# A change to a kernel

A Trainium2 kernel in raw Bass for eight cores. Each change is traced through the code before it is run; then its result is given, and at the end why.

## The inputs

From the reference program:

~~~python
kernel_name = 'mk_dlrm_tower_d1_rec_r8_9a5cf5'
~~~

The reference program's inputs, by name, type and shape, before any split over the cores:

~~~text
dense_ctx: float32 [512, 16]
ids: int32 [512, 48]
tbl_0: float32 [125000, 32]
tbl_1: float32 [1250, 32]
tbl_2: float32 [1000, 32]
tbl_3: float32 [1000, 32]
tbl_4: float32 [125000, 32]
tbl_5: float32 [1250, 32]
tbl_6: float32 [1250, 32]
tbl_7: float32 [1250, 32]
tbl_8: float32 [1250, 32]
tbl_9: float32 [12500, 32]
tbl_10: float32 [1000, 32]
tbl_11: float32 [1250, 32]
tbl_12: float32 [1250, 32]
tbl_13: float32 [1250, 32]
tbl_14: float32 [1000, 32]
tbl_15: float32 [12500, 32]
tbl_16: float32 [12500, 32]
tbl_17: float32 [125000, 32]
tbl_18: float32 [1000, 32]
tbl_19: float32 [12500, 32]
tbl_20: float32 [125000, 32]
tbl_21: float32 [125000, 32]
tbl_22: float32 [12500, 32]
tbl_23: float32 [1250, 32]
tbl_24: float32 [1000, 32]
tbl_25: float32 [1000, 32]
tbl_26: float32 [1000, 32]
tbl_27: float32 [12500, 32]
tbl_28: float32 [1000, 32]
tbl_29: float32 [12500, 32]
tbl_30: float32 [1250, 32]
tbl_31: float32 [125000, 32]
tbl_32: float32 [1250, 32]
tbl_33: float32 [12500, 32]
tbl_34: float32 [1250, 32]
tbl_35: float32 [1000, 32]
tbl_36: float32 [1250, 32]
tbl_37: float32 [12500, 32]
tbl_38: float32 [1250, 32]
tbl_39: float32 [1250, 32]
tbl_40: float32 [1000, 32]
tbl_41: float32 [1000, 32]
tbl_42: float32 [12500, 32]
tbl_43: float32 [1000, 32]
tbl_44: float32 [12500, 32]
tbl_45: float32 [1000, 32]
tbl_46: float32 [1250, 32]
tbl_47: float32 [1000, 32]
W_top1: float32 [208, 512]
b_top1: float32 [512]
W_top2: float32 [512, 256]
b_top2: float32 [256]
W_top3: float32 [256, 1]
L0_rec_W0: float32 [2304, 128]
L0_rec_b0: float32 [128]
L0_rec_W1: float32 [3072, 128]
L0_rec_b1: float32 [128]
~~~

## The kernel

This version passes the check below.

~~~python
from collections import namedtuple
from contextlib import ExitStack
import numpy as np
import concourse.bass as bass
from concourse import mybir
F32 = mybir.dt.float32
F32R = mybir.dt.float32r
F16 = mybir.dt.float16
I32 = mybir.dt.int32
ALU = mybir.AluOpType
ACT = mybir.ActivationFunctionType
AX_X = mybir.AxisListType.X
CORES = 8
NF, K = 48, 32
BATCH = 512 // CORES
C0, HID = 128, 64
N = 512
TB = N // K
TILES = BATCH // TB
NB = 6
NG = 16
NJ1 = HID // NG
NFB = NF // NB
HALF = N // 2
N1, N2, ND = 512, 256, 16
M1, M2 = N1 // 128, N2 // 128
O_ROW = 64
LANES0 = O_ROW + NF
X0_ROWS = [slice(0, O_ROW), slice(O_ROW, LANES0)]
GATHERS0 = TB // 2
QUARTER = HALF // 2
FPG = 128 // TB
GATHERS = NF // FPG
IDS = GATHERS0 + (TILES - 1) * GATHERS
XLO = 64
XROWS = XLO + NF
COVER = [
    [[4, 5, 6, 7, 8, 9, 10, 11, 16, 17, 34, 35, 40, 41, 46, 47],
     [0, 1, 2, 3, 22, 23, 24, 25, 26, 27, 28, 29, 36, 37, 38, 39]],
    [[10, 11, 12, 13, 14, 15, 16, 17, 18, 19, 20, 21, 22, 23, 32, 38],
     [6, 7, 8, 9, 28, 29, 30, 31, 33, 34, 35, 36, 37, 39, 40, 41]],
    [[16, 17, 28, 29, 30, 31, 32, 33, 34, 35, 42, 43, 44, 45, 46, 47],
     [0, 1, 2, 3, 4, 5, 12, 13, 14, 15, 18, 19, 20, 21, 22, 23]],
    [[4, 5, 16, 17, 18, 19, 22, 23, 28, 29, 36, 37, 38, 39, 40, 41],
     [0, 1, 2, 3, 20, 21, 24, 25, 26, 27, 42, 43, 44, 45, 46, 47]],
    [[2, 4, 5, 10, 11, 12, 23, 25, 28, 29, 30, 31, 32, 33, 34, 35],
     [0, 6, 7, 8, 9, 13, 14, 15, 16, 17, 22, 24, 26, 27, 40, 41]],
    [[10, 11, 18, 19, 20, 21, 22, 23, 34, 35, 42, 43, 44, 45, 46, 47],
     [0, 1, 2, 3, 4, 5, 12, 14, 17, 30, 31, 32, 33, 38, 40, 41]],
    [[10, 11, 12, 13, 14, 15, 16, 17, 28, 29, 34, 35, 40, 41, 46, 47],
     [4, 5, 24, 25, 26, 27, 30, 31, 32, 33, 36, 37, 38, 39, 42, 43]],
    [[6, 7, 8, 9, 10, 11, 22, 23, 24, 25, 26, 27, 28, 29, 46, 47],
     [0, 1, 2, 3, 4, 5, 36, 37, 38, 39, 40, 41, 42, 43, 44, 45]],
]
NI0 = (NB, 4)
CH0, CH1 = sum(NI0), NB * NJ1
SEL_A1, SEL_A0, SEL_B = 0, NJ1, NJ1 + 2
NSEL = SEL_B + NB
W_LOTS = [[slice(0, NB), slice(NB, CH0)], [slice(NB * j, NB * (j + 1)) for j in range(NJ1)]]
B_PARTS = [(0, 3), (3, NB)]
WARM_UP = 11
Step = namedtuple("Step", "q layer tile j half D P F")
def make_steps():
    plan = [
        (0, 0, 0, 0, 2, 0, 4), (0, 0, 1, 0, 2, 0, 2), (0, 0, 0, 1, 0, 3, 3), (0, 0, 1, 1, 0, 2, 2),
        (1, 0, 0, 0, 0, 3, 3), (1, 0, 1, 0, 0, 3, 3), (1, 0, 0, 1, 0, 3, 3), (1, 0, 1, 1, 0, 3, 3),
    ]
    layer_1 = [
        [None, None, (1, 3, 2), (1, 3, 2)],
        [(1, 3, 2), (1, 3, 2), (2, 3, 1), (1, 3, 2)],
        [(0, 4, 2), (1, 4, 1), (2, 3, 1), (0, 4, 2)],
        [(0, 4, 2), (1, 4, 1), (2, 3, 1), (2, 2, 2)],
    ]
    layer_0 = [(1, 3, 2), (1, 2, 1)]
    plan += [(0, 1, j, None, *layer_0[j]) for j in range(2)]
    plan += [(1, 0, j, None, *layer_1[0][j]) for j in range(2, NJ1)]
    for t in range(1, TILES):
        if t < TILES - 1:
            plan += [(0, t + 1, j, None, *layer_0[j]) for j in range(2)]
        plan += [(1, t, j, None, *layer_1[t][j]) for j in range(NJ1)]
    return [Step(q, *p) for q, p in enumerate(plan)]
STEPS = make_steps()
for _s in STEPS:
    assert _s.F >= 1 and _s.D + _s.P + _s.F == (NB if _s.layer else NI0[_s.j])
assert not STEPS[0].P
D_MOST, P_MOST, F_MOST = 2, 4, 2
DEPTH = 3
B_SLOTS = 3
GATHERS_FIRST = 3
GATHER_AFTER = (2, 3, 3, 6, 8, 9, 10, 11, 12)
assert GATHERS_FIRST + len(GATHER_AFTER) == (TILES - 2) * GATHERS
SPLIT_LOTS = [[slice(lot.start, lot.stop - min(s.F for s in STEPS if (s.layer, s.j) == (layer, j)))
               for j, lot in enumerate(lots)] for layer, lots in enumerate(W_LOTS)]
def find(layer, tile, j, half=None):
    return next(s for s in STEPS if (s.layer, s.tile, s.j) == (layer, tile, j) and s.half in (None, half))
def before(kind, q):
    return sum({"D": s.D, "P": s.P, "F": s.F}[kind] for s in STEPS[:max(q, 0)])
def steps_with(kind, q):
    return sum({"D": s.D, "P": s.P}[kind] > 0 for s in STEPS[:max(q + 1, 0)])
def lots_of(count):
    return [slice(i, min(i + 2, count)) for i in range(0, count, 2)]
def product_lots(s):
    return lots_of(s.P) if s.P == P_MOST else [slice(0, s.P)]
def cols(s):
    return (0, N) if s.half is None else (s.half * HALF, HALF)
def closes(s):
    return s.j == (NJ1 - 1 if s.layer else len(NI0) - 1)
A_DEPTH = 3
MAKE = {s.q: (s.q - A_DEPTH, 0) for s in STEPS}
MAKE[find(0, 0, 1, 1).q] = (0, 2)
MAKE[find(1, 0, 0, 0).q] = (find(0, 0, 0, 1).q, 5)
MAKE[find(1, 0, 0, 1).q] = (find(1, 0, 0, 0).q, 5)
MAKE[find(0, 1, 0).q] = (find(1, 0, 0, 1).q, 2)
for _t in range(1, TILES):
    for _s in (find(0, _t, 0), find(1, _t, 0)):
        MAKE[_s.q] = max(MAKE[_s.q], (_s.q - A_DEPTH, 4))
for _s in STEPS[A_DEPTH + 1:]:
    MAKE[_s.q] = max(MAKE[_s.q], MAKE[_s.q - 1])
RELU_0_AFTER = {t: find(0, t, 1).q + 2 for t in range(1, TILES)}
RELU_1_AFTER = [find(1, t, NJ1 - 1).q + 2 for t in range(TILES - 1)]
SPLIT_K_IN = {t: find(0, t, 1).q + 3 for t in range(1, TILES)}
SPLIT_X_AFTER = {t: (find(1, 0, 0, 0) if t == 1 else STEPS[find(0, t, 0).q - 3]) for t in range(1, TILES)}
def pair_lanes():
    rows = np.full((2, CH0, 128), -1)
    done = set()
    for j in range(2):
        for i in range(NI0[j]):
            for big_f in range(len(COVER)):
                for lane, g in enumerate(COVER[big_f][j]):
                    f = NB * big_f + i
                    if (min(f, g), max(f, g)) in done:
                        continue
                    done.add((min(f, g), max(f, g)))
                    rows[0, NB * j + i, NFB * lane + big_f] = f * NF + g
                    if f != g:
                        rows[1, NB * j + i, NFB * lane + big_f] = g * NF + f
    assert len(done) == NF * (NF + 1) // 2
    return rows
def selections():
    a0 = np.zeros((128, 2, 128), np.float32)
    a1 = np.zeros((128, NJ1, 128), np.float32)
    b = np.zeros((128, NB, 128), np.float32)
    for lane in range(128):
        big_g, big_f = divmod(lane, NFB)
        for j in range(2):
            g = COVER[big_f][j][big_g]
            a0[[g, XLO + g], j, lane] = 1
        for j in range(NJ1):
            a1[[NJ1 * big_g + j, HID + NJ1 * big_g + j], j, lane] = 1
        for i in range(NB):
            b[[NB * big_f + i, O_ROW + NB * big_f + i], i, lane] = 1
    return np.concatenate([a1, a0, b], axis=1).reshape(128, -1).astype(np.float16)
def tower_kernel(nc, tables, ids, select, w0_fg, w0_gf, w1, bias, dense_t, wt1, bt1, wt2, bt2, wt3, y):
    with ExitStack() as ctx:
        def sb(name, shape, dt):
            return ctx.enter_context(nc.sbuf_tensor(name, shape, dt))
        def bank(name):
            return ctx.enter_context(nc.psum_tensor(name, [128, N], F32))
        def sem(name):
            return ctx.enter_context(nc.semaphore(name))
        ids_and_bases = sb("ids_and_bases", [128, 2, IDS], I32)
        rows = sb("rows", [128, IDS], I32)
        x0 = sb("x0", [128, HALF], F32)
        gathered = sb("gathered", [128, TILES - 1, GATHERS * K], F32)
        x_raw = sb("x_raw", [NF, 2, N], F32)
        x_dram = [nc.dram_tensor(f"x_{t}", (GATHERS, FPG, TB, K), F32, kind="Internal").ap() for t in range(TILES)]
        x_stack = sb("x_stack", [128, 2, N], F32R)
        k_stack = sb("k_stack", [128, 2, N], F32R)
        sel = sb("sel", [128, SEL_B, 128], F32R)
        B = sb("B", [128, B_SLOTS, NB, N], F32)
        at = (nc.sbuf_base + 31) // 32 * 32
        c_p = sb("c_p", [128, DEPTH, P_MOST * N], F32)
        lo_p = nc.alloc_sbuf_tensor_at("lo_p", [128, DEPTH, P_MOST * N], F32R, offset=at)
        c_f = sb("c_f", [128, DEPTH, F_MOST * N], F32)
        hi_p = sb("hi_p", [128, DEPTH, P_MOST * N], F32R)
        hi_d = sb("hi_d", [128, DEPTH, D_MOST * N], F32R)
        lo_d = sb("lo_d", [128, DEPTH, D_MOST * N], F32R)
        w_full = [sb("w0_full", [128, CH0, C0], F32), sb("w1_full", [128, CH1, C0], F32)]
        w_hi = [sb("w0_hi", [128, CH0, C0], F32R), sb("w1_hi", [128, CH1, C0], F32R)]
        w_lo = [sb("w0_lo", [128, CH0, C0], F32R), sb("w1_lo", [128, CH1, C0], F32R)]
        biases = sb("biases", [128, 2 + M1 + M2], F32)
        r1 = sb("r1", [128, N], F32)
        s0 = sb("s0", [128, BATCH], F32)
        s1 = sb("s1", [128, BATCH], F32)
        wt1_sb = w_full[0][:].rearrange("p c n -> p (c n)")[:, 0:2 * N1].rearrange("p (c n) -> p c n", c=2)
        wt2_sb = sb("wt2_sb", [128, M1, N2], F32)
        wt3_sb = sb("wt3_sb", [128, M2], F32)
        h1 = sb("h1", [128, M1, BATCH], F32)
        h2 = sb("h2", [128, M2, BATCH], F32)
        y_sb = sb("y_sb", [1, BATCH], F32)
        flat_p = c_p[:].rearrange("p a n -> p (a n)")
        sel_raw = flat_p[:, 0:NSEL * 64].bitcast(F16).rearrange("p (s l) -> p s l", s=NSEL)
        gf_raw = flat_p[:, NSEL * 64:NSEL * 64 + CH0 * C0].rearrange("p (s l) -> p s l", s=CH0)
        x0_parts = hi_p[:, 0, 0:4 * HALF].rearrange("p (t h n) -> p t h n", t=2, h=2)
        sel_b0 = hi_p[:, 0, 4 * HALF:4 * HALF + NB * 128].rearrange("p (s l) -> p s l", s=NB)
        z0 = [bank("z0_even"), bank("z0_odd")]
        z1 = bank("z1")
        A = [bank(f"A_{i}") for i in range(A_DEPTH)]
        c_d = [bank("c_d_even"), bank("c_d_odd")]
        b_banks = [A[2], z0[1], z1]
        last = STEPS[-1].q
        h1_banks = [A[(last - 1) % A_DEPTH], A[(last - 2) % A_DEPTH], z1, z0[1]]
        h2_banks = [A[last % A_DEPTH], c_d[0]]
        y_bank = c_d[1]
        def sums_of(s):
            c, n = cols(s)
            if s.layer and s.tile == TILES - 1:
                return [(z[:, 0:HALF], slice(half * HALF, (half + 1) * HALF)) for half, z in enumerate((z0[1], z0[0]))]
            if s.layer:
                return [(z1[:, c:c + n], slice(0, n))]
            return [(z0[s.half if s.tile == 0 else (s.tile + 1) % 2][:, c:c + n], slice(0, n))]
        def part(buffer, s, count, depth=DEPTH):
            n = cols(s)[1]
            return buffer[:, s.q % depth, 0:count * n].rearrange("p (c n) -> p c n", n=n)
        ids_in = sem("ids_in")
        sel_in = sem("sel_in")
        w0_in = [sem(f"w0_in_{j}") for j in range(2)]
        w1_in = [sem(f"w1_in_{j}") for j in range(NJ1)]
        bias_in = sem("bias_in")
        mlp_in = sem("mlp_in")
        dense_in = sem("dense_in")
        rows_ready = sem("rows_ready")
        x0_in = [sem(f"x0_in_{half}") for half in range(2)]
        x0_hi = sem("x0_hi")
        x0_lo = sem("x0_lo")
        b0_psum = sem("b0_psum")
        b0_ready = sem("b0_ready")
        gather_done = [sem(f"gather_done_{t}") for t in range(TILES)]
        x_hi = sem("x_hi")
        x_lo = sem("x_lo")
        x_raw_out = [sem(f"x_raw_out_{t}") for t in range(TILES)]
        x_in = [sem(f"x_in_{t}") for t in range(TILES)]
        B_in = [[sem(f"B_in_{t}_{p}") for p in range(len(B_PARTS))] for t in range(TILES)]
        zeroed = sem("zeroed")
        x0_zeroed = sem("x0_zeroed")
        sel_b0_ready = sem("sel_b0_ready")
        sel_ready = sem("sel_ready")
        w0_summed = sem("w0_summed")
        w_hi_ready = [sem("w0_hi_ready"), sem("w1_hi_ready")]
        w_lo_ready = [sem("w0_lo_ready"), sem("w1_lo_ready")]
        A_ready = sem("A_ready")
        prod_d = sem("prod_d")
        prod_p = sem("prod_p")
        prod_f = sem("prod_f")
        hi_d_ready = sem("hi_d_ready")
        hi_p_ready = sem("hi_p_ready")
        lo_d_ready = sem("lo_d_ready")
        lo_p_ready = sem("lo_p_ready")
        used_f = sem("used_f")
        used_d = sem("used_d")
        used_p = sem("used_p")
        half_summed = sem("half_summed")
        relu0 = sem("relu0")
        relu1 = sem("relu1")
        k_hi = sem("k_hi")
        k_lo = sem("k_lo")
        sum0 = sem("sum0")
        sum1 = sem("sum1")
        h1_psum = sem("h1_psum")
        h1_ready = [sem("h1_ready_act"), sem("h1_ready_dve")]
        h2_psum = sem("h2_psum")
        h2_ready = [sem("h2_ready_act"), sem("h2_ready_dve")]
        y_psum = sem("y_psum")
        y_ready = sem("y_ready")
        y_out = sem("y_out")
        block = ctx.enter_context(nc.Block())
        def relus_before(tile, half=None):
            return (half or 0) if tile == 0 else tile + 1
        def wait_summed(eng, s):
            assert s.P or s.D
            if s.P:
                eng.wait_ge(used_p, steps_with("P", s.q))
            else:
                eng.wait_ge(used_d, steps_with("D", s.q))
        def wait_f_free(eng, s):
            if s.q >= DEPTH:
                eng.wait_ge(used_f, s.q - DEPTH + 1)
        def wait_d_free(eng, s):
            if steps_with("D", s.q - DEPTH):
                eng.wait_ge(used_d, steps_with("D", s.q - DEPTH))
        def wait_p_free(eng, s):
            if steps_with("P", s.q - DEPTH):
                eng.wait_ge(used_p, steps_with("P", s.q - DEPTH))
        @block.sync
        def _(sp):
            sp.dma_start(ids_and_bases[:], ids.rearrange("p (h i) -> p h i", h=2)).then_inc(ids_in, 16)
            sp.dma_start(sel_raw, select.rearrange("p (s l) -> p s l", s=NSEL)).then_inc(sel_in, 16)
            for j, lot in enumerate(W_LOTS[0]):
                sp.dma_start(w_full[0][:, lot, :], w0_fg[:, lot, :]).then_inc(w0_in[j], 16)
                sp.dma_start(gf_raw[:, lot, :], w0_gf[:, lot, :]).then_inc(w0_in[j], 16)
            sp.dma_start(biases[:, 0:2], bias).then_inc(bias_in, 16)
            for j, lot in enumerate(W_LOTS[1]):
                if j in (1, 2):
                    sp.wait_ge(x0_in[j - 1], 16 * (GATHERS0 // 2))
                sp.dma_start(w_full[1][:, lot, :], w1[:, lot, :]).then_inc(w1_in[j], 16)
            def send_x(t):
                sp.wait_ge(gather_done[t], 16 * GATHERS)
                sp.dma_start(x_dram[t].rearrange("j f b k -> (f b) j k"),
                             gathered[:, t - 1, :].rearrange("p (j k) -> p j k", k=K)).then_inc(x_raw_out[t], 16)
            def load_raw(t):
                sp.wait_ge(x_raw_out[t], 16)
                if t >= 3:
                    sp.wait_ge(x_lo, t - 2)
                sp.dma_start(x_raw[:, t % 2, :], x_dram[t].rearrange("j f b k -> (j f) (b k)")).then_inc(x_in[t], 16)
            def load_B(t, p):
                lo, hi = B_PARTS[p]
                if t >= B_SLOTS:
                    sp.wait_ge(prod_f, find(1, t - B_SLOTS, NJ1 - 1).q + 1)
                sp.dma_start(B[:, t % B_SLOTS, lo:hi, :], x_dram[t].rearrange("j f b k -> (j f) (b k)")
                             .rearrange("(o F i) n -> o F i n", i=NB, o=1)[:, :, lo:hi, :]
                             .to_broadcast([NG, NFB, hi - lo, N])).then_inc(B_in[t][p], 16)
            def place(t):
                send_x(t)
                load_raw(t)
                load_B(t, 0)
                load_B(t, 1)
            place(1)
            sp.wait_ge(zeroed, 2)
            sp.dma_start(s0[0:ND, :], dense_t).then_inc(dense_in, 16)
            sp.dma_start(biases[:, 2:2 + M1], bt1).then_inc(mlp_in, 16)
            sp.dma_start(biases[:, 2 + M1:2 + M1 + M2], bt2).then_inc(mlp_in, 16)
            sp.dma_start(wt2_sb[:], wt2.rearrange("(c p) n -> p c n", p=128)).then_inc(mlp_in, 16)
            sp.dma_start(wt3_sb[:], wt3).then_inc(mlp_in, 16)
            for t in range(2, TILES):
                place(t)
            sp.wait_ge(used_f, find(0, TILES - 1, 1).q + 1)
            sp.dma_start(wt1_sb, wt1.rearrange("(c p) n -> p c n", p=128)).then_inc(mlp_in, 16)
            sp.wait_ge(y_ready, 1)
            sp.dma_start(y, y_sb[:]).then_inc(y_out, 16)
            sp.wait_ge(y_out, 16)
        @block.gpsimd
        def _(pool):
            pool.memset(x0_parts[0:O_ROW, :, :, QUARTER:].bitcast(F32), 0.0).then_inc(x0_zeroed, 1)
            pool.wait_ge(x0_zeroed, 1)
            pool.memset(x0_parts[O_ROW:, :, :, 0:QUARTER].bitcast(F32), 0.0).then_inc(x0_zeroed, 1)
            pool.wait_ge(x0_zeroed, 2)
            pool.wait_ge(ids_in, 16)
            pool.tensor_tensor(rows[:], ids_and_bases[:, 0, :], ids_and_bases[:, 1, :], ALU.add).then_inc(rows_ready, 1)
            pool.wait_ge(rows_ready, 1)
            for g in range(GATHERS0):
                pool.indirect_dma_start(x0[0:LANES0, g * K:(g + 1) * K], None, tables,
                                        bass.IndirectOffsetOnAxis(rows[0:LANES0, g:g + 1], 0)
                                        ).then_inc(x0_in[g // (GATHERS0 // 2)], 16)
            def gather(t, j):
                at = GATHERS0 + (t - 1) * GATHERS + j
                pool.indirect_dma_start(gathered[:, t - 1, j * K:(j + 1) * K], None, tables,
                                        bass.IndirectOffsetOnAxis(rows[:, at:at + 1], 0)
                                        ).then_inc(gather_done[t], 16)
            def lo_parts(s):
                for lot in lots_of(s.P):
                    pool.wait_ge(hi_p_ready, before("P", s.q) + lot.stop)
                    pool.tensor_tensor(part(lo_p, s, s.P)[:, lot, :], part(c_p, s, s.P)[:, lot, :],
                                       part(hi_p, s, s.P)[:, lot, :].bitcast(F32),
                                       ALU.subtract).then_inc(lo_p_ready, lot.stop - lot.start)
            def split_x(t):
                pool.wait_ge(lo_p_ready, before("P", SPLIT_X_AFTER[t].q + 1))
                pool.wait_ge(x_hi, t)
                pool.tensor_tensor(x_stack[XLO:XROWS, t % 2, :], x_raw[:, t % 2, :],
                                   x_stack[0:NF, t % 2, :].bitcast(F32), ALU.subtract).then_inc(x_lo, 1)
                pool.wait_ge(x_lo, t)
            for j in range(GATHERS):
                gather(1, j)
            later = [(t, j) for t in range(2, TILES) for j in range(GATHERS)]
            for _ in range(GATHERS_FIRST):
                gather(*later.pop(0))
            for s in STEPS:
                if s.P:
                    lo_parts(s)
                for t in SPLIT_X_AFTER:
                    if s == SPLIT_X_AFTER[t]:
                        split_x(t)
                for _ in range(GATHER_AFTER.count(s.q)):
                    gather(*later.pop(0))
        @block.scalar
        def _(act):
            act.wait_ge(sel_in, 16)
            act.activation(sel[:], sel_raw[:, 0:SEL_B], ACT.Copy).then_inc(sel_ready, 1)
            def hi_weights(layer, j):
                lot = SPLIT_LOTS[layer][j]
                if layer:
                    act.wait_ge(w1_in[j], 16)
                else:
                    act.wait_ge(w0_summed, j + 1)
                act.activation(w_hi[layer][:, lot, :], w_full[layer][:, lot, :],
                               ACT.Copy).then_inc(w_hi_ready[layer], 1)
            def x0_hi_part(half):
                act.wait_ge(x0_in[half], 16 * (GATHERS0 // 2))
                for e, rows_of in enumerate(X0_ROWS):
                    act.activation(x0_parts[rows_of, half, 0, e * QUARTER:(e + 1) * QUARTER],
                                   x0[rows_of, half * QUARTER:(half + 1) * QUARTER], ACT.Copy).then_inc(x0_hi, 1)
            def copy_b0(half):
                for pair in range(NB // 2):
                    n = half * (NB // 2) + pair
                    act.wait_ge(b0_psum, n + 1)
                    act.activation(B[:, 0, 2 * pair:2 * pair + 2, half * HALF:(half + 1) * HALF],
                                   b_banks[n % 3][:].rearrange("p (i n) -> p i n", i=2), ACT.Copy).then_inc(b0_ready, 1)
            def split_x(t):
                act.wait_ge(x_in[t], 16)
                act.wait_ge(zeroed, 1)
                if t >= 3:
                    act.wait_ge(A_ready, find(0, t - 2, 1).q + 1)
                act.activation(x_stack[0:NF, t % 2, :], x_raw[:, t % 2, :], ACT.Copy).then_inc(x_hi, 1)
            def hi_parts_d(s):
                n = cols(s)[1]
                if s.D:
                    wait_d_free(act, s)
                for d in range(s.D):
                    g = before("D", s.q) + d
                    act.wait_ge(prod_d, g + 1)
                    act.activation(part(hi_d, s, s.D)[:, d, :], c_d[g % 2][:, 0:n], ACT.Copy).then_inc(hi_d_ready, 1)
            def hi_parts_p(s):
                if s.q == DEPTH:
                    act.wait_ge(A_ready, find(0, 0, 1, 1).q + 1)
                wait_p_free(act, s)
                for lot in lots_of(s.P):
                    made = next(made for made in product_lots(s) if made.stop >= lot.stop)
                    act.wait_ge(prod_p, before("P", s.q) + made.stop)
                    act.activation(part(hi_p, s, s.P)[:, lot, :], part(c_p, s, s.P)[:, lot, :],
                                   ACT.Copy).then_inc(hi_p_ready, lot.stop - lot.start)
            def relu_0(t, half=None):
                last = find(0, t, len(NI0) - 1, half)
                c, n = cols(last)
                wait_summed(act, last)
                if t >= 2:
                    act.wait_ge(A_ready, find(1, t - 2, NJ1 - 1).q + 1)
                z = sums_of(last)[0][0]
                act.activation(k_stack[0:HID, t % 2, c:c + n], z[0:HID], ACT.Relu,
                               bias=biases[0:HID, 0:1]).then_inc(k_hi, 1)
                act.wait_ge(k_hi, relus_before(t, half) + 1)
                act.activation(z, z, ACT.Relu, bias=biases[:, 0:1]).then_inc(relu0, 1)
            def relu_1(t, half=None):
                if half == 0:
                    act.wait_ge(half_summed, 1)
                else:
                    wait_summed(act, find(1, t, NJ1 - 1))
                if t:
                    act.wait_ge(sum1, t)
                sums, at = sums_of(find(1, t, NJ1 - 1))[half or 0]
                act.activation(r1[:, at], sums, ACT.Relu, bias=biases[:, 1:2]).then_inc(relu1, 1)
            hi_weights(0, 0)
            hi_weights(0, 1)
            x0_hi_part(0)
            hi_weights(1, 0)
            copy_b0(0)
            x0_hi_part(1)
            act.wait_ge(bias_in, 16)
            def after(s):
                if s == find(0, 0, 0, 0):
                    hi_weights(1, 1)
                    copy_b0(1)
                if s == find(0, 0, 1, 0):
                    hi_weights(1, 2)
                if s == find(0, 0, 0, 1):
                    relu_0(0, 0)
                if s == find(0, 0, 1, 1):
                    hi_weights(1, 3)
                if s == find(1, 0, 0, 0):
                    relu_0(0, 1)
                for t in range(TILES - 1):
                    if s.q == RELU_1_AFTER[t]:
                        relu_1(t)
            for s in STEPS:
                hi_parts_d(s)
                if s.P:
                    hi_parts_p(s)
                for t in SPLIT_X_AFTER:
                    if s == SPLIT_X_AFTER[t]:
                        split_x(t)
                for t in RELU_0_AFTER:
                    if s.q == RELU_0_AFTER[t]:
                        relu_0(t)
                after(s)
            relu_1(TILES - 1, 0)
            relu_1(TILES - 1, 1)
            act.wait_ge(mlp_in, 16 * 5)
            for m in range(0, M1, 2):
                act.wait_ge(h1_psum, m + 1)
                act.activation(h1[:, m, :], h1_banks[m][:, 0:BATCH], ACT.Relu,
                               bias=biases[:, 2 + m:3 + m]).then_inc(h1_ready[0], 1)
            act.wait_ge(h2_psum, 1)
            act.activation(h2[:, 0, :], h2_banks[0][:, 0:BATCH], ACT.Relu,
                           bias=biases[:, 2 + M1:3 + M1]).then_inc(h2_ready[0], 1)
            act.wait_ge(y_psum, 1)
            act.activation(y_sb[:], y_bank[0:1, 0:BATCH], ACT.Copy).then_inc(y_ready, 1)
        @block.vector
        def _(dve):
            dve.memset(x_stack[32:64].bitcast(F32), 0.0).then_inc(zeroed, 1)
            dve.memset(s0[0:HID, :], 0.0).then_inc(zeroed, 1)
            def sum_w0(j):
                lot = W_LOTS[0][j]
                dve.wait_ge(w0_in[j], 16 * 2)
                dve.tensor_tensor(w_full[0][:, lot, :], w_full[0][:, lot, :], gf_raw[:, lot, :],
                                  ALU.add).then_inc(w0_summed, 1)
            def lo_weights(layer, j):
                lot = SPLIT_LOTS[layer][j]
                if not layer:
                    dve.wait_ge(w0_summed, j + 1)
                dve.wait_ge(w_hi_ready[layer], j + 1)
                dve.tensor_tensor(w_lo[layer][:, lot, :], w_full[layer][:, lot, :], w_hi[layer][:, lot, :].bitcast(F32),
                                  ALU.subtract).then_inc(w_lo_ready[layer], 1)
            def x0_lo_part(half):
                for e, rows_of in enumerate(X0_ROWS):
                    dve.wait_ge(x0_hi, 2 * half + e + 1)
                    here = slice(e * QUARTER, (e + 1) * QUARTER)
                    dve.tensor_tensor(x0_parts[rows_of, half, 1, here],
                                      x0[rows_of, half * QUARTER:(half + 1) * QUARTER],
                                      x0_parts[rows_of, half, 0, here].bitcast(F32), ALU.subtract).then_inc(x0_lo, 1)
            def wait_B(s, upto):
                if s.tile == 0:
                    dve.wait_ge(b0_ready, (s.half or 0) * (NB // 2) + (upto + 1) // 2 if s.layer == 0 else NB)
                    return
                for p, (lo, hi) in enumerate(B_PARTS):
                    if upto > lo:
                        dve.wait_ge(B_in[s.tile][p], 16)
            def products(s):
                c, n = cols(s)
                dve.wait_ge(A_ready, s.q + 1)
                a = A[s.q % A_DEPTH][:, 0:n]
                wide = a.rearrange("p (o n) -> p o n", o=1)
                for d in range(s.D):
                    g = before("D", s.q) + d
                    wait_B(s, s.P + d + 1)
                    if g >= 2:
                        dve.wait_ge(lo_d_ready, g - 1)
                    dve.tensor_tensor(c_d[g % 2][:, 0:n], B[:, s.tile % B_SLOTS, s.P + d, c:c + n], a,
                                      ALU.mult).then_inc(prod_d, 1)
                if s.P:
                    wait_B(s, s.P)
                    wait_p_free(dve, s)
                    for lot in product_lots(s):
                        count = lot.stop - lot.start
                        dve.tensor_tensor(part(c_p, s, s.P)[:, lot, :], B[:, s.tile % B_SLOTS, lot, c:c + n],
                                          wide.to_broadcast([128, count, n]), ALU.mult).then_inc(prod_p, count)
                for t in SPLIT_K_IN:
                    if s.q == SPLIT_K_IN[t]:
                        split_k(t)
                wait_B(s, s.D + s.P + s.F)
                wait_f_free(dve, s)
                dve.tensor_tensor(part(c_f, s, s.F), B[:, s.tile % B_SLOTS, s.D + s.P:s.D + s.P + s.F, c:c + n],
                                  wide.to_broadcast([128, s.F, n]), ALU.mult).then_inc(prod_f, 1)
            def lo_parts_d(s):
                n = cols(s)[1]
                if s.D:
                    wait_d_free(dve, s)
                for d in range(s.D):
                    g = before("D", s.q) + d
                    dve.wait_ge(hi_d_ready, g + 1)
                    dve.tensor_tensor(part(lo_d, s, s.D)[:, d, :], c_d[g % 2][:, 0:n],
                                      part(hi_d, s, s.D)[:, d, :].bitcast(F32), ALU.subtract).then_inc(lo_d_ready, 1)
            def split_k(t, half=None):
                last = find(0, t, len(NI0) - 1, half)
                c, n = cols(last)
                dve.wait_ge(relu0, relus_before(t, half) + 1)
                dve.tensor_tensor(k_stack[HID:, t % 2, c:c + n], sums_of(last)[0][0][0:HID],
                                  k_stack[0:HID, t % 2, c:c + n].bitcast(F32),
                                  ALU.subtract).then_inc(k_lo, 1)
            def sum_0(t, half=None):
                last = find(0, t, len(NI0) - 1, half)
                c, n = cols(last)
                dve.wait_ge(relu0, relus_before(t, half) + 1)
                dve.tensor_reduce(s0[HID:, t * TB + c // K:t * TB + (c + n) // K],
                                  sums_of(last)[0][0][HID:].rearrange("p (b k) -> p b k", k=K),
                                  AX_X, ALU.add).then_inc(sum0, 1)
            def sum_1(t, half=None):
                first, n = (0, N) if half is None else (half * HALF, HALF)
                dve.wait_ge(relu1, t + (half or 0) + 1)
                dve.tensor_reduce(s1[:, t * TB + first // K:t * TB + (first + n) // K],
                                  r1[:, first:first + n].rearrange("p (b k) -> p b k", k=K),
                                  AX_X, ALU.add).then_inc(sum1, 1)
            dve.wait_ge(sel_in, 16)
            dve.tensor_copy(sel_b0, sel_raw[:, SEL_B:]).then_inc(sel_b0_ready, 1)
            sum_w0(0)
            sum_w0(1)
            lo_weights(0, 0)
            lo_weights(0, 1)
            x0_lo_part(0)
            lo_weights(1, 0)
            def after(s):
                if s == find(0, 0, 1, 1):
                    split_k(0, 0)
                    sum_0(0, 0)
                    lo_weights(1, 2)
                if s == find(1, 0, 1, 0):
                    split_k(0, 1)
                    lo_weights(1, 3)
                if s == find(1, 0, 0, 1):
                    sum_0(0, 1)
                for t in range(TILES - 1):
                    if s.q == RELU_1_AFTER[t] + 1:
                        sum_1(t)
                if s.layer and s.j == 0 and 0 < s.tile < TILES - 1:
                    sum_0(s.tile)
                if s.q == SPLIT_K_IN[TILES - 1]:
                    sum_0(TILES - 1)
            for s in STEPS:
                products(s)
                if s == STEPS[0]:
                    x0_lo_part(1)
                if s == STEPS[1]:
                    lo_weights(1, 1)
                lo_parts_d(s)
                after(s)
            sum_1(TILES - 1, 0)
            sum_1(TILES - 1, 1)
            dve.wait_ge(mlp_in, 16 * 5)
            for m in range(1, M1, 2):
                dve.wait_ge(h1_psum, m + 1)
                dve.tensor_scalar(h1[:, m, :], h1_banks[m][:, 0:BATCH], biases[:, 2 + m:3 + m], 0.0,
                                  ALU.add, ALU.max).then_inc(h1_ready[1], 1)
            dve.wait_ge(h2_psum, 2)
            dve.tensor_scalar(h2[:, 1, :], h2_banks[1][:, 0:BATCH], biases[:, 3 + M1:4 + M1], 0.0,
                              ALU.add, ALU.max).then_inc(h2_ready[1], 1)
        @block.tensor
        def _(pe):
            def from_x0(out, which, half):
                matrix = sel[0:LANES0, which, :] if which < SEL_B else sel_b0[0:LANES0, which - SEL_B, :]
                for h in range(2):
                    last = pe.matmul(out, matrix, x0_parts[0:LANES0, half, h, :], start=h == 0, stop=h == 1)
                return last
            def make_A(s):
                if s.q >= A_DEPTH:
                    pe.wait_ge(prod_f, s.q - A_DEPTH + 1)
                out = A[s.q % A_DEPTH]
                c, n = cols(s)
                if s.layer:
                    pe.wait_ge(k_lo, relus_before(s.tile, s.half if s.tile == 0 and s.half is not None else 1) + 1)
                    pe.matmul(out[:, 0:n], sel[:, SEL_A1 + s.j, :], k_stack[:, s.tile % 2, c:c + n],
                              start=True, stop=True).then_inc(A_ready, 1)
                elif s.tile == 0:
                    pe.wait_ge(x0_lo, 2 * s.half + 2)
                    from_x0(out[:, 0:n], SEL_A0 + s.j, s.half).then_inc(A_ready, 1)
                else:
                    pe.wait_ge(x_lo, s.tile)
                    pe.matmul(out[:], sel[0:XROWS, SEL_A0 + s.j, :], x_stack[0:XROWS, s.tile % 2, :],
                              start=True, stop=True).then_inc(A_ready, 1)
            def make_b0(half, pairs):
                pe.wait_ge(x0_lo, 2 * half + 2)
                for pair in pairs:
                    n = half * (NB // 2) + pair
                    if n >= 3:
                        pe.wait_ge(b0_ready, n - 2)
                    for i in range(2):
                        last = from_x0(b_banks[n % 3][:, i * HALF:(i + 1) * HALF], SEL_B + 2 * pair + i, half)
                    last.then_inc(b0_psum, 1)
            def chunks(s, between):
                w_of, hi_of, lo_of = w_full[s.layer], w_hi[s.layer], w_lo[s.layer]
                opens = s.j == 0 and not (s.layer and s.half == 1)
                rounds = [[sums] for sums in sums_of(s)] if s == STEPS[-1] else [sums_of(s)]
                def add(sums, weight, products, start=False, stop=False):
                    for z, at in sums:
                        last = pe.matmul(z, weight, products[:, at], start=start, stop=stop)
                    return last
                for sums in rounds:
                    used_up = sums is rounds[-1]
                    pe.wait_ge(prod_f, s.q + 1)
                    for f in range(s.F):
                        last = add(sums, w_of[:, NB * s.j + s.D + s.P + f, :], part(c_f, s, s.F)[:, f, :],
                                   start=opens and f == 0)
                        if used_up and f == s.F - 1:
                            last.then_inc(used_f, 1)
                        between()
                    pe.wait_ge(w_lo_ready[s.layer], s.j + 1)
                    for first, count, hi, lo, ready, n_before, used in (
                            (s.P, s.D, hi_d, lo_d, lo_d_ready, before("D", s.q), used_d),
                            (0, s.P, hi_p, lo_p, lo_p_ready, before("P", s.q), used_p)):
                        for i in range(count):
                            pe.wait_ge(ready, n_before + i + 1)
                            w = NB * s.j + first + i
                            ends = i == count - 1
                            add(sums, hi_of[:, w, :], part(hi, s, count)[:, i, :])
                            add(sums, hi_of[:, w, :], part(lo, s, count)[:, i, :])
                            last = add(sums, lo_of[:, w, :], part(hi, s, count)[:, i, :],
                                       stop=closes(s) and ends and (first == 0 or not s.P))
                            if ends and used_up:
                                last.then_inc(used, 1)
                            between()
                    if not used_up:
                        last.then_inc(half_summed, 1)
            def h1_of_s0(m):
                pe.matmul(h1_banks[m][:, 0:BATCH], wt1_sb[:, 0, m * 128:(m + 1) * 128], s0[:], start=True, stop=False)
            def start_mlp():
                pe.wait_ge(sum0, relus_before(TILES))
                pe.wait_ge(zeroed, 2)
                pe.wait_ge(dense_in, 16)
                pe.wait_ge(mlp_in, 16 * 5)
                pe.wait_ge(relu0, relus_before(TILES))
                pe.wait_ge(relu1, TILES - 1)
                pe.wait_ge(prod_f, len(STEPS) - 1)
                for m in range(M1 - 1):
                    h1_of_s0(m)
            pe.wait_ge(sel_ready, 1)
            for _ in range(WARM_UP):
                pe.matmul(A[0][:], sel[:, 0, :], sel[:, 0:N // 128, :].rearrange("p s l -> p (s l)"),
                          start=True, stop=True)
            pe.wait_ge(sel_b0_ready, 1)
            pe.wait_ge(x0_zeroed, 2)
            make_b0(0, [0])
            make_A(STEPS[0])
            make_b0(0, range(1, NB // 2))
            make_A(STEPS[1])
            for s in STEPS:
                if s.layer == 0 and s.j == 0:
                    if s.tile:
                        held = 1 if s.tile == 1 else relus_before(s.tile - 1)
                        pe.wait_ge(k_lo, held)
                        pe.wait_ge(sum0, held)
                    elif s.half:
                        pe.wait_ge(b0_ready, NB)
                if s.layer and s.j == 0 and s.half != 1:
                    if s.tile == 0:
                        pe.wait_ge(b0_ready, NB)
                    elif s.tile < TILES - 1:
                        pe.wait_ge(relu1, s.tile)
                    else:
                        pe.wait_ge(k_lo, relus_before(TILES))
                        pe.wait_ge(sum0, relus_before(TILES))
                done = [0]
                def between():
                    if (s.q, done[0]) == (0, 1):
                        make_b0(1, range(NB // 2))
                    if (s.q, done[0]) == (0, 2):
                        pe.wait_ge(b0_ready, NB // 2 + 1)
                        make_A(STEPS[2])
                    for target in STEPS:
                        if target.q >= A_DEPTH and MAKE[target.q] == (s.q, done[0]):
                            make_A(target)
                    done[0] += 1
                between()
                chunks(s, between)
            start_mlp()
            pe.wait_ge(relu1, TILES)
            h1_of_s0(M1 - 1)
            pe.wait_ge(sum1, TILES + 1)
            for m in range(M1):
                pe.matmul(h1_banks[m][:, 0:BATCH], wt1_sb[:, 1, m * 128:(m + 1) * 128], s1[:], start=False,
                          stop=True).then_inc(h1_psum, 1)
            pe.wait_ge(lo_d_ready, before("D", len(STEPS)))
            pe.wait_ge(prod_f, len(STEPS))
            for c in range(M1):
                pe.wait_ge(h1_ready[c % 2], c // 2 + 1)
                for m in range(M2):
                    last = pe.matmul(h2_banks[m][:, 0:BATCH], wt2_sb[:, c, m * 128:(m + 1) * 128], h1[:, c, :],
                                     start=c == 0, stop=c == M1 - 1)
                    if c == M1 - 1:
                        last.then_inc(h2_psum, 1)
            for m in range(M2):
                pe.wait_ge(h2_ready[m], 1)
                last = pe.matmul(y_bank[0:1, 0:BATCH], wt3_sb[:, m:m + 1], h2[:, m, :], start=m == 0, stop=m == M2 - 1)
            last.then_inc(y_psum, 1)
def kernel(**inputs):
    import concourse.bacc as _bacc
    from concourse.bass_utils import run_bass_kernel_spmd as _run
    tables = [np.asarray(inputs[f"tbl_{f}"]) for f in range(NF)]
    sizes = [t.shape[0] for t in tables]
    starts = np.concatenate([[0], np.cumsum(sizes)[:-1]]).astype(np.int32)
    def by_lane(a):
        quarters = a[:TB].reshape(2, 2, GATHERS0 // 2, NF).transpose(1, 3, 0, 2).reshape(2, NF, GATHERS0)
        fill = O_ROW - NF
        first = np.concatenate([quarters[0], quarters[0, :fill], quarters[1], quarters[1, :fill]])
        rest = a[TB:].reshape(TILES - 1, TB, GATHERS, FPG).transpose(3, 1, 0, 2).reshape(128, -1)
        return np.concatenate([first, rest], axis=1)
    fg, gf = pair_lanes()
    w0 = np.asarray(inputs["L0_rec_W0"])
    w0 = np.concatenate([w0, np.zeros((1, C0), w0.dtype)])
    w1 = np.asarray(inputs["L0_rec_W1"]).reshape(NFB, NB, NG, NJ1, C0)
    wt1 = np.asarray(inputs["W_top1"])
    nz = HID + C0
    arrays = {
        "tables": np.concatenate(tables),
        "select": selections(),
        "w0_fg": w0[fg.T],
        "w0_gf": w0[gf.T],
        "w1": w1.transpose(2, 0, 3, 1, 4).reshape(128, CH1, C0),
        "bias": np.stack([np.asarray(inputs["L0_rec_b0"]), np.asarray(inputs["L0_rec_b1"])], axis=1),
        "wt1": np.concatenate([wt1[nz:], np.zeros((HID - ND, N1), wt1.dtype), wt1[:HID], wt1[HID:nz]]),
        "bt1": np.asarray(inputs["b_top1"]).reshape(M1, 128).T,
        "wt2": np.asarray(inputs["W_top2"]),
        "bt2": np.asarray(inputs["b_top2"]).reshape(M2, 128).T,
        "wt3": np.asarray(inputs["W_top3"]).reshape(M2, 128).T,
    }
    arrays = {name: np.ascontiguousarray(a) for name, a in arrays.items()}
    ids, dense = np.asarray(inputs["ids"]), np.asarray(inputs["dense_ctx"])
    bases = by_lane(np.broadcast_to(starts, (BATCH, NF)))
    per_core = []
    for core in range(CORES):
        own = slice(core * BATCH, (core + 1) * BATCH)
        per_core.append({"ids": np.ascontiguousarray(np.concatenate([by_lane(ids[own]), bases], axis=1)),
                         "dense_t": np.ascontiguousarray(dense[own].T)})
    nc = _bacc.Bacc("TRN2", target_bir_lowering=False, num_devices=1)
    args = {}
    for name, a in {**arrays, **per_core[0]}.items():
        args[name] = nc.dram_tensor(name, a.shape, mybir.dt.from_np(a.dtype), kind="ExternalInput").ap()
    args["y"] = nc.dram_tensor("y", (BATCH, 1), F32, kind="ExternalOutput").ap().rearrange("b o -> o b")
    tower_kernel(nc, **args)
    r = _run(nc, [{**arrays, **own} for own in per_core], core_ids=list(range(CORES)))
    return np.concatenate([r.results[core]["y"] for core in range(CORES)])
~~~

## The check

Each version is built for the chip and then run in the instruction-level simulator with its race detector on. The run must end, and the outputs must be finite and agree with the reference within bounds. A version can fail by a data race, a semaphore race, a deadlock, NaN or inf, wrong values, a read of memory that it has not written, or a refusal by the build. The simulator fills memory that was never written with NaN and refuses most reads of bytes that still belong to an earlier tile.

## Change 1, to the kernel above

~~~diff
--- before.py
+++ after.py
@@ -58,6 +58,8 @@
 NSEL = SEL_B + NB
 W_LOTS = [[slice(0, NB), slice(NB, CH0)], [slice(NB * j, NB * (j + 1)) for j in range(NJ1)]]
 B_PARTS = [(0, 3), (3, NB)]
+SENT = [(1, t, j) for t in range(1, TILES) for j in range(NJ1 if t < TILES - 1 else 2)] + [(1, 0, 2), (1, 0, 3)]
+SENT_DEPTH = 2
 WARM_UP = 11
 Step = namedtuple("Step", "q layer tile j half D P F")
 def make_steps():
@@ -99,8 +101,20 @@
     return sum({"D": s.D, "P": s.P}[kind] > 0 for s in STEPS[:max(q + 1, 0)])
 def lots_of(count):
     return [slice(i, min(i + 2, count)) for i in range(0, count, 2)]
+def sent_lot(s):
+    return slice(s.P - 2, s.P) if (s.layer, s.tile, s.j) in SENT else None
+def sent_before(q):
+    return sum(sent_lot(s) is not None for s in STEPS[:max(q, 0)])
+def sent_step(n):
+    return [s.q for s in STEPS if sent_lot(s)][n]
+def pool_before(q):
+    return before("P", q) - 2 * sent_before(q)
 def product_lots(s):
+    if sent_lot(s):
+        return [sent_lot(s)] + lots_of(s.P - 2)
     return lots_of(s.P) if s.P == P_MOST else [slice(0, s.P)]
+def hi_lots(s):
+    return product_lots(s) if sent_lot(s) else lots_of(s.P)
 def cols(s):
     return (0, N) if s.half is None else (s.half * HALF, HALF)
 def closes(s):
@@ -172,6 +186,7 @@
         c_p = sb("c_p", [128, DEPTH, P_MOST * N], F32)
         lo_p = nc.alloc_sbuf_tensor_at("lo_p", [128, DEPTH, P_MOST * N], F32R, offset=at)
         c_f = sb("c_f", [128, DEPTH, F_MOST * N], F32)
+        lo_sent = sb("lo_sent", [128, SENT_DEPTH, 2 * N], F32R)
         hi_p = sb("hi_p", [128, DEPTH, P_MOST * N], F32R)
         hi_d = sb("hi_d", [128, DEPTH, D_MOST * N], F32R)
         lo_d = sb("lo_d", [128, DEPTH, D_MOST * N], F32R)
@@ -246,6 +261,8 @@
         hi_p_ready = sem("hi_p_ready")
         lo_d_ready = sem("lo_d_ready")
         lo_p_ready = sem("lo_p_ready")
+        minus_ready = sem("minus_ready")
+        lo_p_sent = [sem(f"lo_p_sent_{n}") for n in range(SENT_DEPTH)]
         used_f = sem("used_f")
         used_d = sem("used_d")
         used_p = sem("used_p")
@@ -347,13 +364,19 @@
                                         bass.IndirectOffsetOnAxis(rows[:, at:at + 1], 0)
                                         ).then_inc(gather_done[t], 16)
             def lo_parts(s):
-                for lot in lots_of(s.P):
-                    pool.wait_ge(hi_p_ready, before("P", s.q) + lot.stop)
+                if sent_lot(s):
+                    n = sent_before(s.q)
+                    pool.wait_ge(minus_ready, n + 1)
+                    pool.dma_start(lo_sent[:, n % SENT_DEPTH, :].bitcast(F32),
+                                   part(c_p, s, s.P)[:, sent_lot(s), :].rearrange("p c n -> p (c n)"),
+                                   accum_op=ALU.add).then_inc(lo_p_sent[n % SENT_DEPTH], 16)
+                for lot in lots_of(s.P - 2 if sent_lot(s) else s.P):
+                    pool.wait_ge(hi_p_ready, before("P", s.q) + (2 if sent_lot(s) else 0) + lot.stop)
                     pool.tensor_tensor(part(lo_p, s, s.P)[:, lot, :], part(c_p, s, s.P)[:, lot, :],
                                        part(hi_p, s, s.P)[:, lot, :].bitcast(F32),
                                        ALU.subtract).then_inc(lo_p_ready, lot.stop - lot.start)
             def split_x(t):
-                pool.wait_ge(lo_p_ready, before("P", SPLIT_X_AFTER[t].q + 1))
+                pool.wait_ge(lo_p_ready, pool_before(SPLIT_X_AFTER[t].q + 1))
                 pool.wait_ge(x_hi, t)
                 pool.tensor_tensor(x_stack[XLO:XROWS, t % 2, :], x_raw[:, t % 2, :],
                                    x_stack[0:NF, t % 2, :].bitcast(F32), ALU.subtract).then_inc(x_lo, 1)
@@ -412,11 +435,20 @@
                 if s.q == DEPTH:
                     act.wait_ge(A_ready, find(0, 0, 1, 1).q + 1)
                 wait_p_free(act, s)
-                for lot in lots_of(s.P):
-                    made = next(made for made in product_lots(s) if made.stop >= lot.stop)
-                    act.wait_ge(prod_p, before("P", s.q) + made.stop)
+                done = before("P", s.q)
+                for lot in hi_lots(s):
+                    done += lot.stop - lot.start
+                    made = next(made for made in product_lots(s) if made.start <= lot.start and made.stop >= lot.stop)
+                    act.wait_ge(prod_p, done + made.stop - lot.stop)
                     act.activation(part(hi_p, s, s.P)[:, lot, :], part(c_p, s, s.P)[:, lot, :],
                                    ACT.Copy).then_inc(hi_p_ready, lot.stop - lot.start)
+                    if lot == sent_lot(s):
+                        n = sent_before(s.q)
+                        if n >= SENT_DEPTH:
+                            act.wait_ge(used_p, steps_with("P", sent_step(n - SENT_DEPTH)))
+                        act.activation(lo_sent[:, n % SENT_DEPTH, :],
+                                       part(c_p, s, s.P)[:, lot, :].rearrange("p c n -> p (c n)"),
+                                       ACT.Copy, scale=-1.0).then_inc(minus_ready, 1)
             def relu_0(t, half=None):
                 last = find(0, t, len(NI0) - 1, half)
                 c, n = cols(last)
@@ -642,6 +674,10 @@
                     for i in range(2):
                         last = from_x0(b_banks[n % 3][:, i * HALF:(i + 1) * HALF], SEL_B + 2 * pair + i, half)
                     last.then_inc(b0_psum, 1)
+            def lo_of_chunk(s, lo, count, i):
+                if lo is lo_p and sent_lot(s) and i >= s.P - 2:
+                    return lo_sent[:, sent_before(s.q) % SENT_DEPTH, (i - s.P + 2) * N:(i - s.P + 3) * N]
+                return part(lo, s, count)[:, i, :]
             def chunks(s, between):
                 w_of, hi_of, lo_of = w_full[s.layer], w_hi[s.layer], w_lo[s.layer]
                 opens = s.j == 0 and not (s.layer and s.half == 1)
@@ -662,13 +698,18 @@
                     pe.wait_ge(w_lo_ready[s.layer], s.j + 1)
                     for first, count, hi, lo, ready, n_before, used in (
                             (s.P, s.D, hi_d, lo_d, lo_d_ready, before("D", s.q), used_d),
-                            (0, s.P, hi_p, lo_p, lo_p_ready, before("P", s.q), used_p)):
+                            (0, s.P, hi_p, lo_p, lo_p_ready, pool_before(s.q), used_p)):
                         for i in range(count):
-                            pe.wait_ge(ready, n_before + i + 1)
+                            if first == 0 and sent_lot(s) and i >= s.P - 2:
+                                pe.wait_ge(hi_p_ready, before("P", s.q) + 2)
+                                n = sent_before(s.q)
+                                pe.wait_ge(lo_p_sent[n % SENT_DEPTH], 16 * (n // SENT_DEPTH + 1))
+                            else:
+                                pe.wait_ge(ready, n_before + i + 1)
                             w = NB * s.j + first + i
                             ends = i == count - 1
                             add(sums, hi_of[:, w, :], part(hi, s, count)[:, i, :])
-                            add(sums, hi_of[:, w, :], part(lo, s, count)[:, i, :])
+                            add(sums, hi_of[:, w, :], lo_of_chunk(s, lo, count, i))
                             last = add(sums, lo_of[:, w, :], part(hi, s, count)[:, i, :],
                                        stop=closes(s) and ends and (first == 0 or not s.P))
                             if ends and used_up:
~~~

### Trace

1. Hunks in order.
- `SENT`, `SENT_DEPTH = 2`: names layer-1 steps.
- Helpers `sent_lot`, `sent_before`, `sent_step`, `pool_before`, `hi_lots`; `product_lots` puts the sent lot first.
- `lo_sent`, F32R [128, 2, 1024], in SBUF after `c_f`.
- Semaphores `minus_ready` and `lo_p_sent[2]`.
- Pool `lo_parts`: an accumulating DMA of `c_p` into `lo_sent`, and fewer subtracts; `split_x` waits a smaller count.
- Act `hi_parts_p`: new lot order, and a scale -1 copy into `lo_sent`.
- PE: `lo_of_chunk`, new waits, `pool_before` as the base.

2. Steps by hand. TB=16, TILES=4, NJ1=4. q0-7 are the half steps; q8,9 layer 0 tile 1; q10,11 = (1,0,2),(1,0,3); q12,13 layer 0 tile 2; q14-17 layer 1 tile 1; q18,19 layer 0 tile 3; q20-23 layer 1 tile 2; q24-27 layer 1 tile 3. Sent steps are 10,11,14,15,16,17,20,21,22,23,24,25, so n=0..11. Their P is 3 or 4, so `slice(s.P - 2, s.P)` is valid and P-2 is 1 or 2. All have `half` None, so n=512. The last step, q27, which runs in two rounds, is not sent.

3. Does `lo_sent` fit? Bytes per partition:
- ids 208, rows 104, x0 1024, gathered 2304;
- x_raw, x_stack, k_stack 4096 each; sel 3072; B 36864;
- c_p 24576, c_f 12288, hi_p 24576, hi_d and lo_d 12288 each;
- weights 3 × (5120+12288) = 52224; biases 32; r1 2048; s0 and s1 512;
- wt2 4096, wt3 8, h1 1024, h2 512, y 256.

`lo_p` is placed at `at`, over `c_p`, so it adds nothing. The sum is 202592. Adding 8192 gives 210784, about 210848 with 32-byte padding. The Trainium skill's SBUF page leaves 224 − 16 KiB, about 208 KiB. About 2 KiB remains; only an unseen builder reservation of that size would break it.

4. `lo_p` aliases `c_p`: does a Pool subtract destroy the DMA's source? At q=10 (P=3) the DMA reads chunks 1:3 and the subtract runs on `lots_of(1)` = 0:1. At q=20 (P=4) the DMA reads 2:4 and the subtract writes 0:2. These are disjoint columns of slot q%3, so their lack of mutual order is harmless.

5. Product and hi counts. DVE issues `[sent_lot(s)] + lots_of(s.P - 2)`, giving prod_p +2 then +1 (P=3) or +2 (P=4). Act runs the same list: `done` is before+2, then before+3 or before+4, and `made` is the lot itself, so `done + made.stop - lot.stop` equals `done`. For a non-sent P=3 step, `made` is 0:3: lot 0:2 waits before+2+3−2 = before+3, and lot 2:3 also before+3. P=4 non-sent gives +2 and +4. All agree with the old values.

Pool's remaining subtract waits hi_p_ready for before+2+1 (P=3) or before+2+2 (P=4), which includes Act's second lot. `wait_B(s, s.P)` precedes all the lots, so running 1:3 first reads only B columns already awaited.

6. PE counts. Pool now increments lo_p_ready by P−2 on a sent step; `pool_before(q)` = before − 2·sent_before matches that. At q=11, sent_before is 1 and Pool has added one for q10, not three. `split_x` at q15 waits `pool_before(16)`, which Pool itself has already issued, so it is reachable. For i ≥ P−2 PE waits hi_p_ready before+2, and Act's first lot there is the sent one, so both hi chunks are complete.

7. Do two DMAs share a completion semaphore in flight? n and n+2 both use `lo_p_sent[n % 2]`, with targets 16 apart (16 and 32 for n=0 and n=2). The DMA page warns that early engine completions of a later DMA can fill an earlier count. DMA n+2 waits `minus_ready, n + 3`; Act issues that copy only after `used_p` of `sent_step(n)`; PE attaches that increment to the last matmul, issued after waiting the full 16 for DMA n. No overlap is possible.

8. Reuse of `lo_sent` and `c_p`. Act overwrites slot n%2 after `used_p` of the step two sent lots back; matmuls complete in order, so PE's reads of the slot are finished. DVE rewrites `c_p[q%3]` at q+3 after `wait_p_free`, meaning `used_p` for step q, which follows PE's lo_p_sent wait, hence the DMA's reads. The DMA's read-modify-write of `lo_sent` follows `minus_ready`, attached to the copy that fills all 1024 columns, so no unwritten byte is read. That copy itself follows the product through prod_p, and Pool inherits this order.

9. Does Act's new wait make a cycle? It reaches q−2 at closest: q16 waits for PE to finish q14, q22 for q20, q23 for q21, q24 for q22, q25 for q23. Tight places:
- PE at q14 starts on `relu1 ≥ 1`, from Act after q13, which is earlier than q16.
- PE at (17,4) makes A for q20 and needs k_lo from DVE in products(16), whose relu_0(2) Act runs after q15. That precedes Act's wait at q16.
- PE at (21,4) needs split_k(3) in DVE products(22). That needs relu_0(3), which Act issues after q21, when its own wait was only on q17. DVE's P section at 22 waits on step 19. Its D section waits lo_d of step 21, whose hi_d Act issued earlier. So PE finishes q21, and Act at q23 proceeds.
- PE at q24 needs sum0 from DVE after step 22, whose hi_d_ready comes in Act's step 22 before its P work.

Pool, standing at `minus_ready`, holds back only its subtracts of the same step and what it issues later; the gathers end after q12, where only n=0 and n=1 have been passed and for neither does Act make the new wait on used_p. No cycle appears.

10. Operand rules. The Trainium skill's DMA page allows accumulation only from GpSimd, and this DMA is on `pool`. `lo_sent` is bitcast to F32 and `c_p` is F32, so there is no cast. Each row is 1024 fp32, under the 2048 CCE elements; no destination element repeats. Act reads SBUF and writes SBUF; -1.0 is an immediate. `(c n)` merges because the two chunks are adjacent.

11. Are the values right? Act writes round(−c) as F32R, the negative of hi when rounding is symmetric. The DMA adds c, giving c − hi, formerly Pool's subtract. The DMA result is stored as F32 without a rounding write, but the remainder carries only the bits hi dropped, so the F32R read loses little. Whether the builder demands a rounding producer for an F32R matmul operand is not printed; the Trainium skill does not say. The kernel's bitcast memsets also feed F32R matmuls, though they write only zeros. `lo_of_chunk` gives columns 0:512 and 512:1024 for i=P−2 and P−1, matching the flattened lot order; `products[:, at]` still has two dimensions, so tile 3's halves slice properly.

12. Weighing. No failing order, count or address was found. The riskiest new access is the accumulating DMA into `lo_sent`; it is closed in front by `pool.wait_ge(minus_ready, n + 1)` and behind by `pe.wait_ge(lo_p_sent[n % SENT_DEPTH], 16 * (n // SENT_DEPTH + 1))`. Left over are the narrow SBUF margin and a possible build check on F32R producers. The forecast is a pass.

Verdict before the run: it passes the check (chance of passing: 77 in 100).

### Result

The version passed the check.

## Why change 1 passed

A near version failed with a semaphore race:

~~~text
SemaphoreRace: PE (I-1297) waits for semaphore $158 lo_p_sent >= 16, which can be met by Pool (I-213) (incremented it to 16) and also by Pool (I-220) (incremented it to 32): on hardware the wait may pass after either.
~~~

From that version to this one:

~~~diff
--- before.py
+++ after.py
@@ -263,5 +263,5 @@
         lo_p_ready = sem("lo_p_ready")
         minus_ready = sem("minus_ready")
-        lo_p_sent = sem("lo_p_sent")
+        lo_p_sent = [sem(f"lo_p_sent_{n}") for n in range(SENT_DEPTH)]
         used_f = sem("used_f")
         used_d = sem("used_d")
@@ -370,5 +370,5 @@
                     pool.dma_start(lo_sent[:, n % SENT_DEPTH, :].bitcast(F32),
                                    part(c_p, s, s.P)[:, sent_lot(s), :].rearrange("p c n -> p (c n)"),
-                                   accum_op=ALU.add).then_inc(lo_p_sent, 16)
+                                   accum_op=ALU.add).then_inc(lo_p_sent[n % SENT_DEPTH], 16)
                 for lot in lots_of(s.P - 2 if sent_lot(s) else s.P):
                     pool.wait_ge(hi_p_ready, before("P", s.q) + (2 if sent_lot(s) else 0) + lot.stop)
@@ -703,5 +703,6 @@
                             if first == 0 and sent_lot(s) and i >= s.P - 2:
                                 pe.wait_ge(hi_p_ready, before("P", s.q) + 2)
-                                pe.wait_ge(lo_p_sent, 16 * (sent_before(s.q) + 1))
+                                n = sent_before(s.q)
+                                pe.wait_ge(lo_p_sent[n % SENT_DEPTH], 16 * (n // SENT_DEPTH + 1))
                             else:
                                 pe.wait_ge(ready, n_before + i + 1)
~~~

The riskiest access is the accumulating DMA into `lo_sent` with its completion count. DMA n and DMA n+1 can be in flight together: Act's copies for n = 0 and n = 1 skip the `if n >= SENT_DEPTH` wait, and Pool waits only for `minus_ready, n + 1`.

The near version put both on one `lo_p_sent`, and PE waited `16 * (sent_before(s.q) + 1)`. Its message names that wait, `>= 16`, met by I-213 (to 16) or I-220 (to 32); by their counts, one DMA adding 16, these are lots 0 and 1. The DMA page states the rule: partial increments of a later DMA can fill an earlier DMA's count, so each in-flight slot needs its own semaphore.

`lo_p_sent[n % SENT_DEPTH]` separates neighbours. Lots n and n+2 still share one, but cannot overlap. Pool's DMA n+2 needs `minus_ready` n+3; Act makes that copy only after `used_p` of `sent_step(n)`; PE raises `used_p` after waiting the full `16 * (n // SENT_DEPTH + 1)` for lot n. The same chain keeps PE's reads of a `lo_sent` slot ahead of Act's rewrite.

The simulator found no fault; no chip run is shown. The new waits keep the skill page's rule of one semaphore per in-flight slot.

The trace in hindsight. The forecast was right. Step 7 decided it: it asked about DMAs sharing a completion semaphore and closed n and n+2 through `minus_ready`, `used_p` and the full 16. Recounted: 12 sent lots, 202592 bytes before, 210784 after, limit about 208 KiB.

Step 9's list of waits at distance two omits q17 on q15. That one closes as well: the A for q18 made at (15,4) needs `x_lo`, and Act's `split_x(3)` runs in step 15, before q17. Step 5's non-sent P=4 case occurs at no step, since all five P=4 steps are sent.

The result settles the doubts in steps 3 and 11 for the build: the space sufficed and the F32R operand was accepted. Both had rested on builder behaviour not printed.

To carry over. When DMAs that may be in flight together gain a completion semaphore, check that each in-flight slot whose count is waited for separately has its own. Then check that reuse of a slot's semaphore follows, by a chain of waits, the slot's earlier full count or the reader's wait for it.
